# A change to a kernel

A Trainium2 kernel in raw Bass. Each change is traced through the code before it is run; then its result is given, and at the end why.

## The inputs

The reference program's inputs, by name, type and shape:

~~~text
L0_attn_h_t: float32 [1, 2048, 128]
L0_attn_W_DQ: float32 [128, 32]
L0_attn_b_DQ: float32 [32]
L0_attn_W_UQ: float32 [32, 1024]
L0_attn_b_UQ: float32 [1024]
L0_attn_W_DKV: float32 [128, 32]
L0_attn_b_DKV: float32 [32]
L0_attn_W_UK: float32 [32, 1024]
L0_attn_b_UK: float32 [1024]
L0_attn_W_UV: float32 [32, 1024]
L0_attn_b_UV: float32 [1024]
L0_attn_W_QR: float32 [32, 256]
L0_attn_b_QR: float32 [256]
L0_attn_W_KR: float32 [128, 32]
L0_attn_b_KR: float32 [32]
L0_attn_W_O: float32 [1024, 128]
L0_attn_b_O: float32 [128]
L0_ffn_gate_w: float32 [8, 128]
L0_ffn_down_w: float32 [8, 64, 128]
L0_ffn_down_b: float32 [8, 64]
L0_ffn_up_w: float32 [8, 128, 64]
L0_ffn_up_b: float32 [8, 128]
L1_attn_W_emb: float32 [2048, 128]
L1_attn_W_anchor: float32 [64, 64]
L1_attn_W_out: float32 [128, 1024]
L1_attn_b_out: float32 [128]
L1_ffn_w_gate: float32 [128, 8]
L1_ffn_w_g: float32 [8, 128, 176]
L1_ffn_w_u: float32 [8, 128, 176]
L1_ffn_w_d: float32 [8, 176, 128]
~~~

## The kernel

This version passes the check below. Parts that the changes do not touch are left out, as marked.

~~~python
from contextlib import ExitStack
import concourse.bass as bass
from concourse import mybir
ALU = mybir.AluOpType
ACT = mybir.ActivationFunctionType
AX = mybir.AxisListType
F32 = mybir.dt.float32
F32R = mybir.dt.float32r
U32 = mybir.dt.uint32
P = 128
BLK = 512
TPB = BLK // P
EPS = 1e-5
def build_kernel(nc, d, out):
    S, D = d["L0_attn_h_t"].shape[1:]
    NT = S // P
# ... lines 17 to 25 left out
    with ctx:
# ... lines 27 to 30 left out
        ps = ctx.enter_context(nc.psum_tensor("ps", [P, 8, BLK], F32))
# ... lines 32 to 143 left out
        s_const, s_zero, s_unit = sem("s_const"), sem("s_zero"), sem("s_unit")
# ... lines 145 to 147 left out
        s_a_ps, s_wah, s_wal, s_kb_ps, s_kb = sem("s_a_ps"), sem("s_wah"), sem("s_wal"), sem("s_kb_ps"), sem("s_kb")
        s_bkm = sem("s_bkm")
        s_kk_ps, s_cq_ps, s_val_ps = sem("s_kk_ps"), sem("s_cq_ps"), sem("s_val_ps")
        s_kkh, s_cqh, s_kk, s_cq, s_val, s_qcol = (sem(n) for n in ("s_kkh", "s_cqh", "s_kk", "s_cq", "s_val", "s_qcol"))
        s_g_ps, s_g, s_b_ps, s_gb, s_gbias = sem("s_g_ps"), sem("s_g"), sem("s_b_ps"), sem("s_gb"), sem("s_gbias")
        RING = NT
        CPB = NT // 2
        NBLK = H * NB
        NCHUNK = NBLK * CPB
        NG = P // C
        NW = NT // (2 * NG)
        LEAD = CPB + 2
        KLEAD = NB
        def row_pairs(n, slot):
            lin = CPB * n + slot + LEAD
            return [lin] if lin < NCHUNK else []
        def key_parts(n, slot):
            return [n + KLEAD] if slot == 0 and n + KLEAD < H * NB else []
        U = 7
        A_BANK = (4, 2)
        KB_AT = H * C1
        prob = sb("prob", [P, RING, BLK])
        part_sb = sb("part", [P, 2, NG, BLK])
        pair = sb("pair", [P, 2, BLK])
        den_sb = sb("den_sb", [P, BLK])
        den = sb("den", [P, 2, TPB])
        mx = sb("mx", [P, 2, TPB, 4])
        sums_sb = sb("u_sb", [P, 2, BLK])
        rden = sb("rden", [P, 2, TPB])
        s_aside = sem("s_aside")
        s_kps, s_kh, s_key = sem("s_kps"), sem("s_kh"), sem("s_key")
        s_mps, s_mrd, s_sel = sem("s_mps"), sem("s_mrd"), sem("s_nmx")
        s_shift = sem("s_shift")
        s_sc, s_exp, s_pv, s_sum = sem("s_sc"), sem("s_exp"), sem("s_pv"), sem("s_sum")
        s_late, s_pair = sem("s_late"), sem("s_pair")
        def begun(n):
            return 4 if n == 0 else 5 * n + 3
        def paired(n):
            return 5 * n + 9
        s_join = sem("s_join")
        s_usb, s_ops, s_rden, s_acc = sem("s_usb"), sem("s_ops"), sem("s_rden"), sem("s_acc")
        s_ones, s_densb, s_dend = sem("s_ones"), sem("s_densb"), sem("s_dend")
        s_den_ps, DEN_PS0 = s_place, 1
        JOINED = NBLK - 4
        BANK, BEFORE, holds = {}, {}, {}
        def place_item(item, bank):
            BANK[item], BEFORE[item], holds[bank] = bank, holds.get(bank), item
        turn = 0
        for x in range(2 * LEAD):
            place_item(("rows", x), 3 + x % 4)
        for n in range(NBLK):
            todo = []
            for slot in range(CPB):
                for lin in row_pairs(n, slot):
                    todo += [("rows", 2 * lin), ("rows", 2 * lin + 1)]
# ... lines 203 to 209 stand in the diff
                if (slot == 6 and n == NBLK - 3) or (slot == 3 and n == NBLK - 2):
                    todo.append(("out", n - 3))
                if slot == 1 and n == NBLK - 2:
                    todo.append(("sums", n - 2))
                if slot == 6 and 2 <= n < NBLK - 2:
                    todo.append(("sums", n - 2))
                if slot == 6 and n == NBLK - 2:
                    todo.append(("out", n - 2))
            for item in todo:
                place_item(item, 3 + turn % 4)
                turn += 1
        for item, bank in ((("sums", NBLK - 3), 4), (("out", NBLK - 3), 6), (("sums", NBLK - 2), 5), (("norm", 0), 3),
                           (("out", NBLK - 2), 5), (("sums", NBLK - 1), 6), (("norm", 1), 4), (("out", NBLK - 1), 5)):
            place_item(item, bank)
        attn.close()
        late = ctx.enter_context(ExitStack())
        def sb(name, shape, dt=F32):
            return late.enter_context(nc.sbuf_tensor(name, shape, dt))
        hT_hi = sb("hT_hi", [P, S], F32R)
        hT_lo = sb("hT_lo", [P, S], F32R)
        w_hi = [sb(f"w_hi{n}", [P, E * M1], F32R) for n in range(3)]
        with ExitStack() as over:
            w_lo = [over.enter_context(nc.sbuf_tensor(f"w_lo{n}", [P, E * M1], F32R)) for n in range(3)]
        w_raw = [sb(f"w_raw{n}", [P, E * M1]) for n in range(3)]
        cen = emb[:, :, :].rearrange("p (b t) d -> p b (t d)", b=2).rearrange("p b (h a) -> p b h a", a=A)
        prb_hT = hT[:, :, :].rearrange("p (b x) n -> p b (x n)", b=2).rearrange("p b (h a) -> p b h a", a=A)
        prb = [prb_hT[:, 0], prb_hT[:, 1], prb2[:, :, :]]
        nrm = [sb("nrm0", [P, H1, A]), hid0[:, :, :].rearrange("p x n -> p (x n)").rearrange("p (h a) -> p h a", a=A), nrm2]
        phalf = [t.rearrange("p (h a) -> p h a", a=A // 2)
                 for t in (sel[:, :, :, :].rearrange("p j k c -> p (j k c)"), up_x[:, :, :].rearrange("p j n -> p (j n)"))]
        tmax = sb("tmax", [P, 2, H1])
        tsum = sb("tsum", [P, 2, H1])
        trec = sb("trec", [P, 2, H1])
        yT, zz = w_out, w_oT
        asum = sb("asum", [P, 4, HP])
        apart = sb("apart", [P, HP, NT])
        top1 = sb("top1", [P, TPB, E])
        idx1 = sb("idx1", [P, TPB, E], U32)
        idf1 = sb("idf1", [P, 2, TPB, E])
        pd = sb("pd", [P, 2, 4, TPB])
        eq = sb("eq", [P, 4, TPB, E])
        gw = sb("gw", [P, NB, TPB, E])
        def layernorm(tag, wait_x, whole, by_scalar=NB, signals=None, first=0):
            names = ("st", "mv", "ve", "rstd", "hn", "ps", "hT", "lo") + (("nmr", "hns") if by_scalar < NB else ())
            s = signals or {n: sem(f"s_{tag}_{n}") for n in names}
            def normed(eng, b):
                if b < by_scalar:
                    eng.wait_ge(s["hn"], TPB * (first + b + 1))
                else:
                    eng.wait_ge(s["hns"], TPB * (b - by_scalar + 1))
            def on_vector_stats(dve, b):
# ... lines 261 to 263 left out
                if b >= 2:
                    dve.wait_ge(s["rstd"], first + b - 1)
                    if b - 2 >= by_scalar:
                        dve.wait_ge(s["nmr"], 2 * (b - 2 - by_scalar) + 1)
                for i in range(TPB):
                    dve.wait_ge(s["st"], TPB * (first + b) + i + 1)
                    dve.bn_aggr(mv[:, b % 2, i, :], stats[:, b % 2, i, :]).then_inc(s["mv"], 1)
            def on_gpsimd(pool, b):
                pool.wait_ge(s["mv"], TPB * (first + b + 1))
# ... lines 273 to 275 left out
                pool.wait_ge(s["ve"], first + b + 1)
                pool.tensor_tensor(rstd[:, b % 2, :], vare[:, b % 2, :], mhalf[:, :], ALU.pow).then_inc(s["rstd"], 1)
                if b >= by_scalar:
                    pool.tensor_scalar(nmr[:, b % 2, :], mv[:, b % 2, :, 0], -1.0, None, ALU.mult).then_inc(s["nmr"], 1)
                    pool.wait_ge(s["nmr"], 2 * (b - by_scalar) + 1)
                    pool.wait_ge(s["rstd"], first + b + 1)
                    pool.tensor_tensor(nmr[:, b % 2, :], nmr[:, b % 2, :], rstd[:, b % 2, :], ALU.mult).then_inc(s["nmr"], 1)
            def norm(eng, b):
                if b >= by_scalar:
                    eng.wait_ge(s["nmr"], 2 * (b - by_scalar + 1))
                else:
                    eng.wait_ge(s["rstd"], first + b + 1)
# ... lines 288 to 300 left out
            def on_scalar(act, b, bank):
                act.wait_ge(s["ps"], first + b + 1)
# ... lines 303 to 306 left out
            def on_vector_lo(dve, b, bank):
                cols = slice(b * BLK, (b + 1) * BLK)
                dve.wait_ge(s["hT"], first + b + 1)
# ... lines 310 to 344 left out
        def pieces(c):
            first, behind = c * P, (c + 1) * P
            return [(e, max(e * M1, first) - first, min((e + 1) * M1, behind) - first)
                    for e in range(E) if e * M1 < behind and (e + 1) * M1 > first]
# ... lines 349 to 354 left out
        GATE_STEPS, READ_SCORES, DIFF = 11, 2, 4
# ... lines 356 to 367 left out
        with nc.Block() as block:
# ... lines 369 to 458 left out
            def _(act):
# ... lines 460 to 496 left out
                def queries_hi(b, bank):
                    act.wait_ge(s_cq_ps, b + 1)
                    act.activation(q_rows[:, b, :], ps[:, bank, :], ACT.Identity, bias=unit[:, B_CQM:B_CQM + 1],
                                   scale=unit[:, M_CQ:M_CQ + 1]).then_inc(s_cqh, 1)
                def absorbed_hi(m):
                    act.wait_ge(s_a_ps, m + 1)
                    act.copy(wa_hi[:, 4 * m:4 * (m + 1), :], ps[:, A_BANK[m], :].rearrange("p (h c) -> p h c", h=4)).then_inc(s_wah, 1)
                def folded():
                    for m in range(2):
                        act.wait_ge(s_g_ps, m + 1)
                        act.copy(proj[:, 4 * m:4 * (m + 1), :], ps[:, BANK["folded", m], :].rearrange("p (h n) -> p h n", h=4)).then_inc(s_g, 1)
                def keys_hi(e, bank):
                    h, b = e // NB, e % NB
                    if e == 4 * NB:
                        act.wait_ge(s_kb, 4)
# ... lines 512 to 514 left out
                def sums(n):
                    act.wait_ge(s_pv, NW * (n + 1))
                    if n >= 3:
                        act.wait_ge(s_ops, n - 2)
                    act.copy(u_sb[n % 3].rearrange("r (i p) -> r i p", i=TPB),
                             ps[:, U, :].rearrange("r (p i) -> r i p", i=TPB)).then_inc(s_usb, 1)
                def sums_out(n):
                    act.wait_ge(s_ones, n + 1)
                    if n >= 1:
                        act.wait_ge(s_dend, 16 * n)
                    if n < NBLK - 1:
                        act.copy(den_sb[:, 0:P], ps[:, BANK["sums", n], 0:P]).then_inc(s_densb, 1)
                    else:
                        act.copy(den_sb[:, :].rearrange("r (i p) -> r i p", i=TPB),
                                 ps[:, BANK["sums", n], :].rearrange("r (p i) -> r i p", i=TPB)).then_inc(s_densb, 1)
                def exponential(n, t):
                    g = NT * n + t
                    act.wait_ge(s_sc, g + 1)
                    if g >= RING and t == 0:
                        act.wait_ge(s_pv, NW * (n - 1) + 1)
                        act.wait_ge(s_sum, begun(n - 1))
                    elif g >= RING and t == 2 * NG:
                        act.wait_ge(s_pv, NW * n)
                        if n < NBLK - 1:
                            act.wait_ge(s_late, 16 * n)
                        else:
                            act.wait_ge(s_pair, 2 * n - 1)
                    elif g >= RING and t == 3 * NG:
                        act.wait_ge(s_pair, 2 * n)
                    act.activation(prob[:, g % RING, :], ps[:, g % 3, :], ACT.Exp, scale=SCALE).then_inc(s_exp, 1)
                rows_T(0)
                rows_T(1)
                act.wait_ge(s_bkm, 1)
                act.wait_ge(s_bkm, 2)
                latents_hi(0, 0)
                act.wait_ge(s_zero, 3)
                weights_T(0)
                weights_T(1)
                latents_hi(1, U)
                queries_hi(0, 3)
                rows_T(2)
                absorbed_hi(0)
                rows_T(3)
                act.wait_ge(s_kb, 2)
                keys_hi(0, 3)
                keys_hi(1, 5)
                weights_T(2)
                latents_hi(2, 0)
                latents_hi(3, 2)
                keys_hi(2, U)
# ... lines 565 to 572 stand in the diff
                            sums(n - 1)
                        if t == (14 if n < NBLK - 2 else 4) and n >= 2:
                            sums_out(n - 2)
                        if t == 10 and n == NBLK - 1:
                            sums_out(n - 1)
                        if t % 2 == 0 and t >= 2:
                            for e in key_parts(n, t // 2 - 1):
# ... lines 580 to 586 stand in the diff
                            ln0_act(act, 0, 3)
                ln0_act(act, 1, 4)
                sums_out(NBLK - 1)
                sums(NBLK - 1)
                act.wait_ge(s_an_ps, 1)
                act.wait_ge(s_aside, NB + 1)
                act.copy(anchors2[0:A, 0:A], ps[0:A, 0, 0:A]).then_inc(s_an, 1)
                act.copy(anchors2[A:P, A:P], ps[0:A, 0, 0:A]).then_inc(s_an, 1)
                act.activation(gate0T[:, :], ps[:, 0, AT_GATE:AT_GATE + E], ACT.Copy, scale=1.0 / S).then_inc(s_an, 1)
                act.wait_ge(s_up_ps, 1)
                act.copy(up_x[:, :, :], ps[:, 7, :].rearrange("p (j n) -> p j n", j=E // 2)).then_inc(s_upx, 1)
                ln0_act(act, 2, 3)
                def anchors_hi(m):
                    act.wait_ge(s_wa_ps, m + 1)
                    act.copy(w_a_hi[:, m * BLK:(m + 1) * BLK], ps[:, 7 - 2 * m, :]).then_inc(s_wa2, 1)
                def values1(r):
                    act.wait_ge(s_wv_ps, r + 1)
                    act.copy(w_v[:, bass.ds(8 * (r // 2) + r % 2, 4, step=2), :],
                             ps[:, V_BANK[r], :].rearrange("p (h n) -> p h n", h=4)).then_inc(s_wv, 1)
                def hidden(b):
                    act.wait_ge(s_h0_ps, b + 1)
                    if b >= 2:
                        act.wait_ge(s_y0_ps, b - 1)
                    act.activation(hid0[:, b % 2, :], ps[:, 6 + b % 2, :], ACT.Gelu, bias=sel_b[:, :]).then_inc(s_h0, 1)
                for m in range(2):
                    act.wait_ge(s_wo_ps, m + 1)
                    act.copy(w_oT[:, 4 * m:4 * (m + 1), :], ps[:, 1 + m, :].rearrange("p (h n) -> p h n", h=4)).then_inc(s_wo, 1)
                anchors_hi(0)
                anchors_hi(1)
                act.wait_ge(s_gv, 2)
                act.activation(g8[:, EXPD, :], g8[:, TOP, :], ACT.Exp, bias=g1[:, 0:1], accum_out=g1[:, 1:2]).then_inc(s_ge, 1)
                act.activation(warm[:, :], ones_row[:, 0:1], ACT.Gelu)
                ln0_act(act, 3, 4)
                act.wait_ge(s_sd_ps, 1)
                act.copy(sel_dT[:, :], ps[:, 3, 0:P]).then_inc(s_sdT, 1)
                values1(0)
                act.wait_ge(s_gb_ps, 1)
                act.copy(gb[:, :], ps[0:E, 0, AT_GB:AT_GB + P]).then_inc(s_gbc, 1)
                act.wait_ge(s_selb, 1)
                hidden(0)
                act.wait_ge(s_tw, 1)
                act.activation(sel_uT[:, :], ps[:, 2, 0:D], ACT.Copy, scale=top_w[:, :]).then_inc(s_suT, 1)
                act.wait_ge(s_b0_ps, 1)
                act.copy(bias0[:, :], ps[:, 0, AT_BIAS:AT_BIAS + D]).then_inc(s_b0, 1)
                hidden(1)
                hidden(2)
                hidden(3)
                act.activation(warm[:, :], ones_row[:, 0:1], ACT.Exp)
# ... lines 635 to 718 left out
            def _(pool):
# ... lines 720 to 767 left out
                def columns(b):
                    pool.wait_ge(s_cq, b + 1)
# ... lines 770 to 772 left out
                def add_bias(b):
                    pool.wait_ge(s_gbias, 1)
                    xb = X[:, TPB * b:TPB * (b + 1), :]
                    pool.tensor_tensor(xb, xb, g_bias[:, :].unsqueeze(1).to_broadcast([P, TPB, D]), ALU.add).then_inc(s_aside, 1)
                def spread_row(r, rows):
                    v = spread_f[r:r + rows, :, :]
# ... lines 779 to 792 left out
                def tiles(n, first, count):
                    at = (NT * n + first) % RING
                    return prob[:, at:at + count, :]
# ... lines 796 to 892 left out
            def _(dve):
# ... lines 894 to 910 left out
                def queries_lo(b, bank):
                    dve.wait_ge(s_cqh, b + 1)
                    dve.scalar_tensor_tensor(out=q_rows[:, b, :], in0=ps[:, bank, :], scalar=unit[:, B_CQ:B_CQ + 1],
                                             in1=q_rows[:, b, :].bitcast(F32), op0=ALU.add, op1=ALU.subtract).then_inc(s_cq, 1)
                def absorbed_lo(m):
                    dve.wait_ge(s_wah, m + 1)
                    heads = slice(4 * m, 4 * (m + 1))
                    dve.tensor_tensor(wa_lo[:, heads, :], ps[:, A_BANK[m], :].rearrange("p (h c) -> p h c", h=4),
                                      wa_hi[:, heads, :].bitcast(F32), ALU.subtract).then_inc(s_wal, 1)
# ... lines 920 to 925 left out
                def chunk_max(lin):
                    n, c = lin // CPB, lin % CPB
                    if lin < LEAD:
                        at = 2 * (c // TPB)
                        dve.wait_ge(s_mps, 2 * lin + 2)
                        dve.tensor_reduce(mx[:, n % 2, c % TPB, at:at + 2], ps[:, BANK["rows", 2 * lin]:BANK["rows", 2 * lin] + 2, :], AX.X,
                                          ALU.max).then_inc(s_mrd, 2)
                        return
                    for j in range(2):
                        at = 2 * (c // TPB) + j
                        dve.wait_ge(s_mps, 2 * lin + j + 1)
                        dve.tensor_reduce(mx[:, n % 2, c % TPB, at:at + 1], ps[:, BANK["rows", 2 * lin + j], :], AX.X,
                                          ALU.max).then_inc(s_mrd, 1)
                def minus_max(n):
                    dve.wait_ge(s_mrd, 2 * CPB * (n + 1))
# ... lines 941 to 951 left out
                def key_biases(m, bank):
                    heads = slice(4 * m, 4 * (m + 1))
                    dve.wait_ge(s_kb_ps, m + 1)
                    dve.tensor_scalar(kcol[:, heads], ps[:, bank, KB_AT + 4 * m:KB_AT + 4 * (m + 1)], unit[:, E_SH:E_SH + 1], None,
                                      ALU.add).then_inc(s_kb, 1)
                    dve.wait_ge(s_kb, 2 * m + 1)
                    dve.tensor_scalar(kcol_m[:, heads], kcol[:, heads], unit[:, M_KEY:M_KEY + 1], None, ALU.mult).then_inc(s_kb, 1)
                def values():
                    dve.wait_ge(s_val_ps, 1)
                    dve.tensor_tensor(val[:, :, :], ps[:, U, :].rearrange("p (t c) -> p t c", c=C),
                                      b_v[:, :].unsqueeze(1).to_broadcast([P, NT, C]), ALU.add).then_inc(s_val, 1)
# ... lines 963 to 965 left out
                        dve.reciprocal(rden[:, n % 2, :], den[:, n % 2, :]).then_inc(s_rden, 1)
                    else:
                        dve.wait_ge(s_den_ps, DEN_PS0 + 1)
                        dve.reciprocal(rden[:, n % 2, :], ps[:, BANK["sums", n], 0:TPB]).then_inc(s_rden, 1)
                def accumulate(n):
                    k = n % NB
                    dve.wait_ge(s_ops, n + 1)
                    if n < NB:
                        dve.wait_ge(s_aside, k + 1)
                    dve.wait_ge(s_rden, n + 1)
                    for i in range(TPB):
                        xt = X[:, TPB * k + i, :]
                        last = dve.scalar_tensor_tensor(out=xt, in0=ps[:, BANK["out", n], i * P:(i + 1) * P], scalar=rden[:, n % 2, i:i + 1], in1=xt,
                                                        op0=ALU.mult, op1=ALU.add)
                    last.then_inc(s_acc, 1)
                dve.memset(qr_at[:, :, :], 0.0).then_inc(s_zero, 1)
                dve.memset(w_cq[:, SH:P], 0.0)
                dve.memset(uqT[:, :, :], 0.0).then_inc(s_zero, 1)
                dve.memset(ukT[:, :, :], 0.0).then_inc(s_zero, 1)
                norm_stats(0)
                norm_stats(1)
                norm(0)
                norm_stats(2)
                norm(1)
                norm_stats(3)
                norm(2)
                dve.wait_ge(s_bkm, 1)
                dve.wait_ge(s_bkm, 2)
                latents_lo(0, 0)
                norm(3)
                latents_lo(1, U)
                queries_lo(0, 3)
                absorbed_lo(0)
                key_biases(0, 6)
                keys_lo(0, 3)
                keys_lo(1, 5)
                latents_lo(2, 0)
                chunk_max(0)
                latents_lo(3, 2)
                chunk_max(1)
                keys_lo(2, U)
                keys_lo(3, 0)
                for lin in range(2, CPB):
                    chunk_max(lin)
                    if lin == 4:
                        dve.wait_ge(s_b_ps, 1)
                        dve.wait_ge(ld_w, 16 * N_LD_W)
# ... lines 1013 to 1022 stand in the diff
                        for lin in lins:
                            chunk_max(lin)
                        for e in key_parts(n, slot - 1):
                            keys_lo(e, BANK["keys", e])
                        if slot == 1 and n < 2:
                            queries_lo(n + 2, BANK["queries", n + 2])
                        if slot == 2 and n == 0:
                            values()
                        if CPB * (n + 2) - 1 in lins:
                            minus_max(n + 1)
                        if slot == 1 and 4 <= n < NBLK - 2:
                            denominators(n - 4)
                            accumulate(n - 4)
                        if (slot == 6 and n == NBLK - 3) or (slot == 3 and n == NBLK - 2):
                            denominators(n - 3)
                            accumulate(n - 3)
                        if slot == 6 and n == NBLK - 2:
                            denominators(n - 2)
                            accumulate(n - 2)
                            ln0_stats(dve, 0)
                        if n == NBLK - 2 and slot == 7:
                            late_sums(n, 0)
                            late_sums(n, 1)
                        if n == NBLK - 1:
                            if slot == 0:
                                ln0_norm(dve, 0)
                            elif slot == 3:
                                denominators(n - 2)
                                accumulate(n - 2)
                                ln0_stats(dve, 1)
                            elif slot == 5:
                                ln0_norm(dve, 1)
                            elif slot == 7:
                                denominators(n - 1)
                                accumulate(n - 1)
                                ln0_stats(dve, 2)
                ln0_norm(dve, 2)
                denominators(NBLK - 1)
                accumulate(NBLK - 1)
                ln0_stats(dve, 3)
                dve.wait_ge(ln0["hT"], NB + 3)
                dve.tensor_reduce(hsum[:, NB:NB + 1], hsum[:, 0:NB - 1], AX.X, ALU.add).then_inc(s_pooled, 1)
                ln0_norm(dve, 3)
                dve.wait_ge(s_pool_ps, 1)
                dve.wait_ge(s_pooled, 1)
                dve.tensor_tensor(pooled[:, :], ps[:, 0, AT_POOL:AT_POOL + 1], hsum[:, NB:NB + 1], ALU.add).then_inc(s_pooled, 1)
                done = [0]
                def step(ins):
# ... lines 1071 to 1166 left out
                def gate_top(b):
                    first = GATE_STEPS * b
# ... lines 1169 to 1173 left out
                    dve.wait_ge(s_d1, first + 1)
# ... lines 1175 to 1177 left out
                    dve.wait_ge(s_d1, first + READ_SCORES)
                    dve.tensor_copy(idf1[:, b % 2, :, :], idx1[:, :, :]).then_inc(s_d1, 1)
                    dve.tensor_tensor(pd[:, b % 2, 0, :], top1[:, :, 1], top1[:, :, 0], ALU.subtract).then_inc(s_d1, 1)
                def gate_weights(b):
                    first = GATE_STEPS * b
                    dve.wait_ge(s_d1, first + DIFF)
# ... lines 1184 to 1188 left out
                    dve.wait_ge(s_d1, first + 8)
# ... lines 1190 to 1192 left out
                    dve.wait_ge(s_d1, first + 10)
# ... lines 1194 to 1221 left out
                    if by_product(n):
                        dve.wait_ge(s_bp, sum(by_product(x) for x in range(n + 1)))
                        gates_of = ps[:, 4 + n % 2, :]
                    else:
                        dve.wait_ge(ld_gall[n % GR], g_count(n))
                        gates_of = g_all[:, n % GR, :]
                    if n >= 2:
                        dve.wait_ge(s_hlo, n - 1)
                    dve.tensor_tensor(hid[:, n % 2, :], gates_of, prod[:, n % 2, :], ALU.mult).then_inc(s_hid, 1)
                    if n == 0:
                        ln2_norm(dve, 3)
                    elif n == 1:
                        gate_weights(1)
                    elif n == 2:
                        gate_top(2)
                    elif n == 3:
                        ln2_lo(dve, 3, NORM_BANK[3])
                    elif n == 4:
                        gate_weights(2)
                    elif n == 6:
                        gate_top(3)
                    elif n == 7:
                        gate_weights(3)
                    elif n in (8, 10, 12):
                        gates_lo(n // 2 - 3)
                    if n % CH == 8 and n > CH or n == NS - 1:
                        o = n // CH if n == NS - 1 else n // CH - 1
                        dve.wait_ge(s_yt_ps, o + 1)
                        xb = X[:, TPB * o:TPB * (o + 1), :]
                        dve.tensor_tensor(xb, ps[:, 7, :].rearrange("p (i n) -> p i n", i=TPB), xb, ALU.add).then_inc(s_x4, 1)
            @block.tensor
            def _(pe):
                def rows_T(b):
                    pe.wait_ge(s_hn, TPB * (b + 1))
                    for i in range(TPB):
                        last = pe.transpose(ps[:, (0, 1, 2, 1)[b], i * P:(i + 1) * P], hn[:, TPB * b + i, :], ident[:, :])
                    last.then_inc(s_hT_ps, 1)
                def weights_T(j, w):
                    for h in range(H):
                        last = pe.transpose(ps[:, 4 + j, h * C1:(h + 1) * C1], w[:, h * DK:(h + 1) * DK], ident[0:C1, 0:C1])
                    last.then_inc(s_wT_ps, 1)
                def spin(count, bank):
                    for _ in range(count):
                        pe.matmul(ps[:, bank, 0:P], ident[:, :], ident[:, :], start=True, stop=True)
                def latents(b, bank):
                    pe.matmul(ps[:, bank, :], w_kk[:, :], hT[:, b, :], start=True, stop=True).then_inc(s_kk_ps, 1)
                def queries(b, bank):
                    pe.matmul(ps[:, bank, :], w_cq[:, :], hT[:, b, :], start=True, stop=True).then_inc(s_cq_ps, 1)
# ... lines 1270 to 1281 stand in the diff
                    last.then_inc(s_kb_ps, 1)
                def folded():
                    for h in range(H):
                        for j in range(NG):
                            last = pe.matmul(ps[C * j:C * (j + 1), BANK["folded", h // 4], (h % 4) * D:(h % 4 + 1) * D], uvT[:, h, 0:C],
                                             w_o[:, h, :], start=True, stop=True)
                        if h % 4 == 3:
                            last.then_inc(s_g_ps, 1)
                def chunks_read(count):
                    pe.wait_ge(s_mrd, 2 * min(count, NCHUNK))
                def keys(e, bank):
                    h, b = e // NB, e % NB
                    cols = kk[:, b * BLK:(b + 1) * BLK]
                    pe.matmul(ps[:, bank, :], wa_hi[:, h, :], cols, start=True, stop=False)
                    pe.matmul(ps[:, bank, :], wa_lo[:, h, :], cols, start=False, stop=True).then_inc(s_kps, 1)
                def half_rows(lin, j):
                    n, c = lin // CPB, lin % CPB
                    h, k = n // NB, n % NB
                    i, half = c % TPB, c // TPB
                    if n % NB == 0 and i == 0 and j == 0:
                        pe.wait_ge(s_key, NB * h + 2 * (half + 1))
                    if h == 0 and c == 0 and j == 0:
                        pe.wait_ge(s_cq, k + 1)
                    c0 = (2 * half + j) * BLK
                    pe.matmul(ps[:, BANK["rows", 2 * lin + j], :], q_rows[:, k, i * P:(i + 1) * P], key[:, h % KBUF, c0:c0 + BLK],
                              start=True, stop=True).then_inc(s_mps, 1)
                def rows(lin):
                    half_rows(lin, 0)
                    half_rows(lin, 1)
                def scores(n, t):
                    g = NT * n + t
                    if t == 0:
# ... lines 1314 to 1319 stand in the diff
                    kind, x = BEFORE[item]
                    if kind == "rows":
                        pe.wait_ge(s_mrd, x + 1)
                    elif kind == "keys":
                        pe.wait_ge(s_key, x + 1)
                    elif kind == "queries":
                        pe.wait_ge(s_cq, x + 1)
                    elif kind == "folded":
                        pe.wait_ge(s_g, x + 1)
                    elif kind == "norm":
                        pe.wait_ge(ln0["hT"], NB + x + 1)
                    elif kind == "sums":
                        pe.wait_ge(s_densb, x + 1)
                    elif kind == "out":
                        pe.wait_ge(s_acc, x + 1)
                def output(n):
                    bank_read(("out", n))
                    pe.wait_ge(s_usb, n + 1)
                    if n == 0:
                        pe.wait_ge(s_g, 2)
                    for i in range(TPB):
                        last = pe.matmul(ps[:, BANK["out", n], i * P:(i + 1) * P], u_sb[n % 3][:, i * P:(i + 1) * P], proj[:, n // NB, :],
                                         start=True, stop=True)
                    last.then_inc(s_ops, 1)
                def weighted(n, w):
                    if w == 0 and n >= 1:
                        pe.wait_ge(s_usb, n)
                    if w == 0 and n == 0:
                        pe.wait_ge(s_val, 1)
                    weigh(n, range(2 * NG * w, 2 * NG * (w + 1)))
                def weigh(n, tiles):
                    pe.wait_ge(s_exp, NT * n + tiles[-1] + 1)
                    for t in tiles:
                        x = t % NG
                        last = pe.matmul(ps[C * x:C * (x + 1), U, :], val[:, t, :], prob[:, (NT * n + t) % RING, :], start=(t < NG), stop=(t >= NT - NG))
                    if tiles[-1] % (2 * NG) == 2 * NG - 1:
                        last.then_inc(s_pv, 1)
                def totals(n):
                    if n == 0:
                        pe.wait_ge(s_const, N_CONST)
                    bank_read(("sums", n))
                    if n < JOINED:
                        pe.wait_ge(s_join, 16 * (n + 1))
                        parts = [part[n % 3][:, g, :] for g in (0, 2)]
                    else:
                        if n < NBLK - 2:
                            pe.wait_ge(s_sum, paired(n))
                        else:
# ... lines 1368 to 1374 left out
                def last_totals(g):
                    n = NBLK - 1
                    if g == 0:
                        bank_read(("sums", n))
# ... lines 1379 to 1390 left out
                spin(14, U)
                rows_T(0)
                pe.wait_ge(ld_k, 16 * N_LD_K)
                pe.wait_ge(s_zero, 2)
                pe.wait_ge(s_hT, 1)
                latents(0, 0)
                rows_T(1)
                pe.wait_ge(ld_u, 16 * N_LD_U)
                weights_T(0, uq)
                weights_T(1, uk)
                pe.wait_ge(s_hT, 2)
                latents(1, U)
                queries(0, 3)
                rows_T(2)
                pe.wait_ge(s_wT, 2)
                pe.wait_ge(s_place, 1)
                pe.wait_ge(ld_q, 16 * N_LD_Q)
                absorbed(0)
                key_biases(0, 6)
                rows_T(3)
                pe.wait_ge(s_wal, 1)
                pe.wait_ge(s_kk, 1)
                pe.wait_ge(s_cq, 1)
                keys(0, 3)
                pe.wait_ge(s_kk, 2)
                keys(1, 5)
                pe.wait_ge(ld_w, 16 * N_LD_W)
                pe.wait_ge(s_kb, 1)
                weights_T(2, uv)
                pe.wait_ge(s_hT, 3)
                latents(2, 0)
                pe.wait_ge(s_hT, 4)
                latents(3, 2)
                rows(0)
                pe.wait_ge(s_wT, 3)
                rows(1)
                pe.wait_ge(s_kk, 3)
                keys(2, U)
                pe.wait_ge(s_kk, 4)
                keys(3, 0)
                chunks_read(1)
                rows(2)
                chunks_read(2)
                rows(3)
                for h in range(H):
                    last = pe.matmul(ps[0:1, 1, 0:D], uvT[:, h, C:C1], w_o[:, h, :], start=(h == 0), stop=(h == H - 1))
                last.then_inc(s_b_ps, 1)
                chunks_read(3)
# ... lines 1439 to 1466 stand in the diff
                        for lin in row_pairs(n, slot):
                            bank_read(("rows", 2 * lin))
                            half_rows(lin, 0)
                        scores(n, 2 * slot + 1)
                        for lin in row_pairs(n, slot):
                            bank_read(("rows", 2 * lin + 1))
                            half_rows(lin, 1)
                        for e in key_parts(n, slot):
                            bank_read(("keys", e))
                            keys(e, BANK["keys", e])
# ... lines 1477 to 1490 stand in the diff
                            output(n - 3)
                        if slot == 6 and n == NBLK - 2:
# ... lines 1493 to 1498 stand in the diff
                            last_totals(0)
                            last_totals(1)
                        if slot == 1 and n >= 1:
                            weighted(n - 1, 1)
                        if slot == 1 and n >= NBLK - 2:
                            totals(n - 2)
                        if n == NBLK - 1:
                            if slot == 2:
                                output(n - 2)
                            elif slot == 4:
                                totals(n - 1)
                                bank_read(("norm", 0))
                                ln0_pe(pe, 0, 3)
                            elif slot == 7:
                                output(n - 1)
                                last_totals(2)
                                bank_read(("norm", 1))
                                ln0_pe(pe, 1, 4)
                                weigh(n, range(2 * NG, 3 * NG))
                last_totals(3)
                weigh(NBLK - 1, range(3 * NG, NT))
                pe.wait_ge(s_exp, NT * NBLK)
                pe.wait_ge(ld_l1a, 16 * N_LD_L1A)
                pe.wait_ge(ld_l0, 16 * N_LD_L0)
                last_denominators()
                output(NBLK - 1)
                pe.transpose(ps[0:A, 0, 0:A], anchor[:, :], ident[0:A, 0:A])
                pe.transpose(ps[:, 0, AT_GATE:AT_GATE + E], gate0[:, :], ident[0:E, 0:E]).then_inc(s_an_ps, 1)
                for j in range(E // 2):
                    last = pe.transpose(ps[:, 7, j * P:(j + 1) * P], up0[:, 2 * j:2 * (j + 1), :].rearrange("p e c -> p (e c)"), ident[:, :])
                last.then_inc(s_up_ps, 1)
                pe.wait_ge(ln0["hT"], NB + 1)
                ln0_pe(pe, 2, 3)
                for m in range(2):
                    for q in range(4):
                        hp = 4 * m + q
                        last = pe.transpose(ps[:, 1 + m, q * P:(q + 1) * P], w_out[:, hp * P:(hp + 1) * P], ident[:, :])
                    last.then_inc(s_wo_ps, 1)
                def anchor_weights(m):
                    if m == 0:
                        pe.wait_ge(s_upx, 1)
                    else:
                        pe.wait_ge(s_acc, NBLK)
                    for q in range(4):
                        last = pe.matmul(ps[:, 7 - 2 * m, q * P:(q + 1) * P], emb[:, 4 * m + q, :], anchors2[:, :], start=True, stop=True)
                    last.then_inc(s_wa_ps, 1)
                def value(r, q):
                    h = 8 * (r // 2) + 2 * q + r % 2
# ... lines 1547 to 1837 left out
~~~

## The check

Each version is built for the chip and then run in the instruction-level simulator with its race detector on. The run must end, and the outputs must be finite and agree with the reference within bounds. A version can fail by a data race, a semaphore race, a deadlock, NaN or inf, wrong values, a read of memory that it has not written, or a refusal by the build. The simulator fills memory that was never written with NaN and refuses most reads of bytes that still belong to an earlier tile. The race detector takes semaphore waits and drains, with what follows from them, as order. Queue order serves between TensorE's matmuls and transposes, except in the row-tile case below; on another engine it does not order a compute instruction's write after an earlier compute instruction's read, whatever the distance. It also counts as data races, when nothing orders them, two engines on one PSUM bank and 32-partition quadrant, reads included; two matmuls from different row tiles of one tiling mode into one bank and quadrant; and two Pool instructions in which different Q7 cores both read or both write the same 16 partitions, the cores being counted from each operand's start partition. A wait on an engine's compute instruction covers its earlier compute instructions. Most reads of SBUF or PSUM bytes last written under another tensor's name are refused, padding included.

## Change 1, to the kernel above

~~~diff
--- before.py
+++ after.py
@@ -203,7 +203,7 @@
                 todo += [("keys", e) for e in key_parts(n, slot)]
                 if slot == 0 and n < 2:
                     todo.append(("queries", n + 2))
-                if slot == 5 and n == 0:
+                if slot == 6 and n == 0:
                     todo += [("folded", 0), ("folded", 1)]
                 if slot == 1 and 4 <= n < NBLK - 2:
                     todo.append(("out", n - 4))
@@ -565,8 +565,8 @@
                 keys_hi(3, 0)
                 act.wait_ge(s_b_ps, 2)
                 act.copy(g_bias[:, :], ps[:, 1, 0:D]).then_inc(s_gbias, 1)
+                queries_hi(1, 0)
                 absorbed_hi(1)
-                queries_hi(1, 0)
                 for n in range(NBLK):
                     for t in range(NT):
                         if t == 4 and n >= 1:
@@ -580,7 +580,7 @@
                                 keys_hi(e, BANK["keys", e])
                         if t == 2 and n < 2:
                             queries_hi(n + 2, BANK["queries", n + 2])
-                        if t == 12 and n == 0:
+                        if t == 14 and n == 0:
                             folded()
                         exponential(n, t)
                         if n == NBLK - 1 and t == 10:
@@ -1013,10 +1013,10 @@
                         dve.tensor_tensor(g_b[:, :], ps[0:1, 1, 0:D], b_o[:, :], ALU.add).then_inc(s_gb, 1)
                 minus_max(0)
                 queries_lo(1, 0)
+                chunk_max(CPB)
                 absorbed_lo(1)
                 key_biases(1, 1)
-                for lin in range(CPB, LEAD):
-                    chunk_max(lin)
+                chunk_max(CPB + 1)
                 for n in range(NBLK):
                     for slot in range(CPB):
                         lins = row_pairs(n, slot)
@@ -1270,12 +1270,13 @@
                 def values(t):
                     return pe.matmul(ps[:, U, t * C:(t + 1) * C], hT[:, t // TPB, t % TPB * P:(t % TPB + 1) * P], w_kk[:, 0:C],
                                      start=True, stop=True)
-                def absorbed(m):
-                    for h in range(4 * m, 4 * (m + 1)):
+                def absorbed(m, first=0, count=4):
+                    for h in range(4 * m + first, 4 * m + first + count):
                         o = ps[:, A_BANK[m], (h % 4) * P:(h % 4 + 1) * P]
                         pe.matmul(o, ukT[:, h, :], uqT[:, h, :], start=True, stop=False)
                         last = pe.matmul(o, qr_at[:, h, :], place[:, :], start=False, stop=True)
-                    last.then_inc(s_a_ps, 1)
+                    if first + count == 4:
+                        last.then_inc(s_a_ps, 1)
                 def key_biases(m, bank):
                     for h in range(4 * m, 4 * (m + 1)):
                         last = pe.matmul(ps[:, bank, KB_AT + h:KB_AT + h + 1], uqT[:, h, :], ukb[:, h:h + 1], start=True, stop=True)
@@ -1314,6 +1315,12 @@
                         pe.wait_ge(s_shift, 16 * (n + 1))
                     if g >= 3:
                         pe.wait_ge(s_exp, g - 2)
+                    elif g == 0:
+                        pe.wait_ge(s_cq, 2)
+                    elif g == 1:
+                        pe.wait_ge(s_kb, 3)
+                    else:
+                        pe.wait_ge(s_wal, 2)
                     pe.matmul(ps[:, g % 3, :], key[:, n // NB % KBUF, t * P:(t + 1) * P], q_cols[:, n % NB, :],
                               start=True, stop=True).then_inc(s_sc, 1)
                 def bank_read(item):
@@ -1439,28 +1446,25 @@
                 rows(4)
                 chunks_read(4)
                 rows(5)
-                absorbed(1)
+                absorbed(1, 0, 1)
                 chunks_read(5)
                 rows(6)
                 pe.wait_ge(s_gb, 1)
-                key_biases(1, 1)
                 pe.wait_ge(s_const, N_ONES)
                 pe.matmul(ps[:, 1, 0:D], ones_row[:, :], g_b[:, :], start=True, stop=True).then_inc(s_b_ps, 1)
+                absorbed(1, 1, 1)
                 chunks_read(6)
                 rows(7)
                 queries(1, 0)
-                for t in range(2 * TPB):
-                    values(t)
                 chunks_read(7)
                 rows(8)
+                absorbed(1, 2, 2)
+                pe.wait_ge(s_gbias, 1)
+                key_biases(1, 1)
                 chunks_read(8)
                 rows(9)
-                for t in range(2 * TPB, 3 * TPB):
+                for t in range(TPB):
                     values(t)
-                pe.wait_ge(s_kb, 3)
-                pe.wait_ge(s_gbias, 1)
-                pe.wait_ge(s_cq, 2)
-                pe.wait_ge(s_wal, 2)
                 for n in range(NBLK):
                     for slot in range(CPB):
                         scores(n, 2 * slot)
@@ -1477,14 +1481,11 @@
                         if slot == 0 and n < 2:
                             bank_read(("queries", n + 2))
                             queries(n + 2, BANK["queries", n + 2])
-                        if slot == 1 and n == 0:
-                            for t in range(3 * TPB, NT):
+                        if slot in (1, 2) and n == 0:
+                            for t in range(6 * slot - 2, 6 * slot + 4):
                                 last = values(t)
-                            last.then_inc(s_val_ps, 1)
-                        if slot == 5 and n == 0:
-                            bank_read(("folded", 0))
-                            bank_read(("folded", 1))
-                            folded()
+                            if slot == 2:
+                                last.then_inc(s_val_ps, 1)
                         if slot == 1 and 4 <= n < NBLK - 2:
                             output(n - 4)
                         if (slot == 6 and n == NBLK - 3) or (slot == 3 and n == NBLK - 2):
@@ -1493,6 +1494,10 @@
                             output(n - 2)
                         if slot == 6:
                             weighted(n, 0)
+                        if slot == 6 and n == 0:
+                            bank_read(("folded", 0))
+                            bank_read(("folded", 1))
+                            folded()
                         if slot == 6 and 2 <= n < NBLK - 2:
                             totals(n - 2)
                         if slot == 6 and n == NBLK - 1:
~~~

### Trace

**Step 1. The hunks, in order.**
- Placement: `("folded", 0)` and `("folded", 1)` move from slot 5 to slot 6 of n=0, which touches `BANK`/`BEFORE` for banks 3..6.
- ACT prologue: `queries_hi(1, 0)` (bank 0, `s_cqh`) now precedes `absorbed_hi(1)` (bank 2, `s_wah`).
- ACT loop: `folded()` moves from t=12 to t=14.
- DVE prologue: `chunk_max(CPB)` moves ahead of `absorbed_lo(1)`. `chunk_max(CPB + 1)` stays after `key_biases(1, 1)`.
- PE `absorbed` gains `first`, `count` and a conditional `s_a_ps` increment.
- PE `scores`: g=0, 1, 2 wait on `s_cq` 2, `s_kb` 3 and `s_wal` 2.
- PE prologue: `absorbed(1)` is split 1+1+2, `key_biases(1, 1)` moves behind rows(8), only values 0..3 remain, and the final four waits are removed or moved.
- PE loop: values 4..15 go in slots 1 and 2, and `folded` at slot 5 is removed.
- PE loop: `folded` follows `weighted(0, 0)` in slot 6.

**Step 2. Sizes.** `rows(9)` is the last prologue chunk, so LEAD=10, CPB=8, NT=16. `kk` has four blocks, so NB=4. `values` fills bank U with 16 pieces of C columns, so C=32 and NG=4. This agrees with `t == 2 * NG` and `3 * NG` falling inside 16 tiles. NW=2.

**Step 3. Folded placement.** By hand for n=0 (turn starts at 0):
- slot 0: rows20→3, rows21→4, keys4→5, queries2→6
- slot 1: rows22→3, 23→4
- slot 2: 24→5, 25→6
- slot 3: 26→3, 27→4
- slot 4: 28→5, 29→6
- slot 5: 30→3, 31→4
- slot 6: 32→5, 33→6, folded0→3, folded1→4
- slot 7: 34→5, 35→6

The item count is 20 as before, so every bank from n=1 on is unchanged. Does PE issue in that order? In slot 6 it issues half rows 32 and 33, `weighted(0, 0)` (bank 7), then folded. Slot 7 follows. The order matches.

BEFORE[rows32]=rows28, BEFORE[rows33]=rows29, BEFORE[folded0]=rows30, BEFORE[folded1]=rows31, BEFORE[rows34]=rows32, BEFORE[rows36]=folded0, BEFORE[rows37]=folded1. Folded waits `s_mrd` 31 and 32, which `chunk_max(15)` at DVE slot 5 supplies. rows36 waits `s_g` 1 and rows37 waits `s_g` 2, so ACT's reads of banks 3 and 4 are over first. `chunk_max` for lin ≥ 10 reads `BANK["rows", 2 * lin + j]` singly, so it does not need adjacent banks. Closed.

**Step 4. Can ACT's `folded()` at t=14 stall PE?** ACT has done exponentials 0..13 by then. PE before folded needs `scores(0, 13)` with `s_exp` ≥ 11, and `weighted(0, 0)` with `s_exp` ≥ 8 and `s_val` 1. All come from earlier ACT or DVE work. PE slot 7 needs `s_exp` 12 and 13, also before t=14. PE at n=1 slot 0 needs `s_exp` ≥ 14 for g=16, which exponential 13 meets. Then rows36 needs `s_g` 1, and ACT's folded is waiting only for `s_g_ps`, already raised. The first consumer, `output(0)`, waits `s_g` 2 at n=4. No cycle.

**Step 5. Split of absorbed(1).** `absorbed(0)`: 0+4=4, increments. `absorbed(1, 0, 1)`: 1, no. `absorbed(1, 1, 1)`: 2, no. `absorbed(1, 2, 2)`: 4, increments `s_a_ps` to 2. Heads 4, 5, 6 and 7 are each covered once.

Could a later start wipe a partial sum? The Trainium skill's PSUM page says `first_mm` clears the bits of the whole bank in the quadrants written, not the data. Each head's start and accumulating matmul are adjacent, so head 5's start comes when head 4 is complete. Between the parts no instruction writes bank 2: rows use 3..6, the ones matmul uses bank 1, `queries(1, 0)` bank 0. The earlier tenant of bank 2, `latents(3, 2)`, is released by `pe.wait_ge(s_kk, 4)`. `absorbed_hi(1)` waits `s_a_ps` 2, and `last.then_inc` covers earlier pieces.

**Step 6. Bank 1.** The chain for `s_b_ps` 1 is read by DVE into `g_b`, and PE waits `s_gb` 1. The ones matmul raises `s_b_ps` to 2 and ACT copies `g_bias` and raises `s_gbias`. The moved `key_biases(1, 1)` now stands behind `pe.wait_ge(s_gbias, 1)`, so PE does not write while ACT reads. It writes columns at `KB_AT + 4`, outside 0:D. DVE reads them after `s_kb_ps` 2, which follows the ACT read, so no ACT/DVE collision arises. `scores(0, 1)` writes bank 1 after `s_kb` 3, the increment of the DVE instruction that read PSUM; the instruction of the fourth increment reads `kcol`, not PSUM. Closed.

**Step 7. Banks 0 and 2 at the first scores.** `queries(1, 0)` writes bank 0 after keys(3): `half_rows` for lin=4 has half=1, i=0, so it waits `s_key` 4, which covers `keys_hi` and `keys_lo` of bank 0 and of U. `scores(0, 0)` waits `s_cq` 2. `queries_lo(1, 0)` comes after `s_cqh` 2, so both readers are done. `scores(0, 2)` waits `s_wal` 2, behind `absorbed_hi(1)` too. From g=3 the old `s_exp` rule applies.

Is anything between now missing the hoisted waits? Slot 0 issues rows20/21, keys(4) and queries(2). keys(4) uses head 1, which belongs to `absorbed(0)` and the prologue's `s_wal` 1. Heads 4 and up are used for e ≥ 16, at n=12, long after g=2. rows20 uses `q_rows` block 1, released at rows(8) by `s_cq` 2.

**Step 8. Prologue cycle hunt.** PE:
- queries(1,0) is issued.
- rows(8) waits `s_mrd` 14 and `s_cq` 2.
- `absorbed(1, 2, 2)` follows.
- Then `s_gbias` and key_biases.
- Then `s_mrd` 16, rows(9), values.

With the old ACT order, `absorbed_hi(1)` ahead of `queries_hi(1, 0)` would have waited for a matmul behind rows(8). The swap removes that: ACT does g_bias, queries_hi and then absorbed_hi.

DVE does minus_max(0), then queries_lo, giving `s_cq` 2. chunk_max(8) needs `s_mps` 18, met by rows(8). absorbed_lo needs `s_wah` 2, key_biases needs `s_kb_ps` 2, and chunk_max(9) needs `s_mps` 20. PE's `s_mrd` 16 is already met by chunks 0..7. In slot 0, rows20 needs `s_mrd` 17 and rows21 needs 18, both from chunk_max(8). scores(0,1) needs `s_kb` 3, and keys(4) needs 19 from chunk_max(9). Each is produced by work not waiting on PE's later steps. The inside of `minus_max` is left out, but its place before `queries_lo(1, 0)` is unchanged.

**Step 9. Prologue row banks.** rows(8) writes banks 3 and 4, whose tenants 12 and 13 are read at `s_mrd` 14. rows(9) writes 5 and 6, tenants 14 and 15, read at 16. Moving chunk_max(8) writes `mx[:, 1]` while minus_max(0) concerns half 0. No overlap.

**Step 10. Values.** Prologue t=0..3. Slot 1: range(4, 10). Slot 2: range(10, 16). All 16 are written once. `last.then_inc(s_val_ps, 1)` fires only in slot 2. DVE `values()` waits for it at its slot 2, after chunk_max(12), whose half rows PE issues earlier in slot 2. PE does not need DVE's later work to reach values(15). Scores 4 and 5 need only `s_exp` 2 and 3. Bank U is next written by `weighted(0, 0)` behind `s_val` 1. The old occupant keys(2, U) was released in step 7. Each piece has its own start and its own 32 columns, so cleared bits harm nothing.

**Step 11. Row tiles.** The ones matmul has contraction 1. Its bank-1 neighbour `key_biases(1, 1)` writes disjoint columns, and the PE wait on `s_gbias` lies between them, so the earlier write is complete. Closed.

**Step 12. Weighing.** No fault was found. The riskiest new access is `scores(0, 1)` and `key_biases(1, 1)` sharing bank 1 with ACT and DVE readers. It is closed by `pe.wait_ge(s_gbias, 1)` and `pe.wait_ge(s_kb, 3)`. The riskiest ordering is rows(8) before the last part of `absorbed(1)`, closed by `queries_hi(1, 0)` standing ahead of `absorbed_hi(1)`. The forecast is a pass.

Verdict before the run: it passes the check (chance of passing: 95 in 100).

### Result

The version passed the check. It also gave the right result on a Trainium2 chip.

## Why change 1 passed

A near version failed with a data race:

~~~text
PsumBankConflict: PSUM bank conflict (core 0): DVE READ(ps) and the earlier PE WRITE(ps) both use PSUM bank 1, partitions 0-31, and nothing orders them: the earlier instruction is PE instruction #119 and engine DVE is only synchronized with PE instructions through #118.
Prior Instruction I-6193 :  PE Matmult wait:S[s_const]>=16 out=[dt.float32@ps_set+512:[[4096, 128], [1, 128]]] in=[dt.float32@g_b_set:[[128, 1], [1, 128]], dt.float32@ones_row_set:[[128, 1], [1, 128]]] start_tensor_calc=True stop_tensor_calc=True tile_size=(32, 128) tile_position=(0, 0)  update:S[s_b_ps]++1
[cut]
~~~

From that version to this one:

~~~diff
--- before.py
+++ after.py
@@ -564,8 +564,8 @@
                 keys_hi(2, U)
                 keys_hi(3, 0)
+                act.wait_ge(s_b_ps, 2)
+                act.copy(g_bias[:, :], ps[:, 1, 0:D]).then_inc(s_gbias, 1)
                 queries_hi(1, 0)
                 absorbed_hi(1)
-                act.wait_ge(s_b_ps, 2)
-                act.copy(g_bias[:, :], ps[:, 1, 0:D]).then_inc(s_gbias, 1)
                 for n in range(NBLK):
                     for t in range(NT):
@@ -1320,5 +1320,4 @@
                     elif g == 1:
                         pe.wait_ge(s_kb, 3)
-                        pe.wait_ge(s_gbias, 1)
                     else:
                         pe.wait_ge(s_wal, 2)
@@ -1451,4 +1450,7 @@
                 chunks_read(5)
                 rows(6)
+                pe.wait_ge(s_gb, 1)
+                pe.wait_ge(s_const, N_ONES)
+                pe.matmul(ps[:, 1, 0:D], ones_row[:, :], g_b[:, :], start=True, stop=True).then_inc(s_b_ps, 1)
                 absorbed(1, 1, 1)
                 chunks_read(6)
@@ -1458,8 +1460,6 @@
                 rows(8)
                 absorbed(1, 2, 2)
-                pe.wait_ge(s_gb, 1)
+                pe.wait_ge(s_gbias, 1)
                 key_biases(1, 1)
-                pe.wait_ge(s_const, N_ONES)
-                pe.matmul(ps[:, 1, 0:D], ones_row[:, :], g_b[:, :], start=True, stop=True).then_inc(s_b_ps, 1)
                 chunks_read(8)
                 rows(9)
~~~

Bank 1 of `ps` is the tight place. It holds the ones matmul result that ACT copies into `g_bias`, then the columns that DVE reads in `key_biases(1, 1)`. The message names the bank and the partitions, not the columns: two engines on one PSUM bank and quadrant need an order, even at different columns. The Trainium skill's PSUM page says the same of the chip.

In the near version PE issued `key_biases(1, 1)` first and the ones matmul after it. DVE's wait `dve.wait_ge(s_kb_ps, m + 1)` reached only PE #118, likely the last `key_biases` matmul. The ones matmul, #119, could write bank 1 while DVE read it.

Here the ones matmul comes first, before `absorbed(1, 1, 1)`. PE then holds at `pe.wait_ge(s_gbias, 1)` before `key_biases(1, 1)`. That wait needs ACT's copy, which needs `s_b_ps` 2. So `s_kb_ps` 2 stands behind both the ones matmul and ACT's read, and DVE meets neither. The increment of `s_kb` to 3 comes from the DVE instruction that reads bank 1, so `scores(0, 1)` inherits the whole chain and the near version's extra `s_gbias` wait at g=1 is unnecessary.

The trace in hindsight. The forecast was right. Step 6 decided it: "now stands behind `pe.wait_ge(s_gbias, 1)`" puts `key_biases(1, 1)`, whose `s_kb_ps` 2 DVE waits for, behind the ones matmul and ACT's read. It spoke of the ACT/DVE pair; the PE write against the DVE read, which the near version hit, is closed by the same chain, though the trace did not name it. Recounts agree: `s_mrd` 14 and 16 before rows(8) and rows(9), 17 to 19 for rows20, rows21 and keys(4), and values in 4, 6 and 6 pieces. Step 8 leaned on `minus_max`, partly left out. The pass settles that doubt for the checker.

To carry over. When matmuls sharing a PSUM bank are reordered, check for each reader that its wait covers every matmul issued to that bank which does not itself wait for the reader, not only the one that made its columns, and that the other engine's read of the bank is ordered against it too.
